# A change to a kernel

A Trainium2 kernel in raw Bass. Each change is traced through the code before it is run; then its result is given, and at the end why.

## The inputs

From the reference program:

~~~python
kernel_name = 'mk_hybrid_d2_jaxref_r8_e9aa1a'
~~~

The reference program's inputs, by name, type and shape:

~~~text
L0_attn_a_x: float32 [8, 512, 128]
L0_attn_a_Wq: float32 [128, 128]
L0_attn_a_bq: float32 [128]
L0_attn_a_Wk: float32 [128, 128]
L0_attn_a_bk: float32 [128]
L0_attn_a_Wv: float32 [128, 128]
L0_attn_a_bv: float32 [128]
L0_attn_a_Wo: float32 [128, 128]
L0_attn_a_bo: float32 [128]
L0_attn_b_W_qkv: float32 [128, 384]
L0_attn_b_u_qkv: float32 [384]
L0_attn_b_sigma_qkv: float32 [1]
L0_attn_b_W_proj: float32 [128, 128]
L0_attn_b_u_proj: float32 [128]
L0_attn_b_sigma_proj: float32 [1]
L0_ffn_Wr: float32 [128, 8]
L0_ffn_W1: float32 [8, 128, 512]
L0_ffn_W2: float32 [8, 512, 128]
L1_attn_a_norm1_w: float32 [128]
L1_attn_a_norm2_w: float32 [128]
L1_attn_a_g_wq: float32 [128, 128]
L1_attn_a_g_kv_down: float32 [128, 32]
L1_attn_a_g_k_up: float32 [32, 32]
L1_attn_a_g_v_up: float32 [32, 32]
L1_attn_a_g_wo: float32 [128, 128]
L1_attn_a_l_wq: float32 [128, 128]
L1_attn_a_l_wk: float32 [128, 32]
L1_attn_a_l_wv: float32 [128, 32]
L1_attn_a_l_wo: float32 [128, 128]
L1_attn_b_Wu: float32 [256, 128]
L1_attn_b_bu: float32 [256]
L1_attn_b_Wv: float32 [256, 128]
L1_attn_b_bv: float32 [256]
L1_attn_b_Wo: float32 [128, 256]
L1_attn_b_bo: float32 [128]
L1_attn_b_zero: float32 [8, 1]
L1_attn_b_pos: float32 [8, 255]
L1_ffn_qweights: int32 [6, 128, 128]
L1_ffn_scales: float32 [6, 128, 8]
L1_ffn_biases: float32 [6, 128]
L1_ffn_lora_a: float32 [6, 32, 128]
L1_ffn_lora_b: float32 [6, 128, 32]
L1_ffn_ln_gamma: float32 [3, 128]
L1_ffn_ln_beta: float32 [3, 128]
~~~

## The kernel

This version passes the check below. Parts that the changes do not touch are left out, as marked.

~~~python
from contextlib import ExitStack
import numpy as np
import concourse.bass as bass
from concourse import mybir
F32 = mybir.dt.float32
BF16 = mybir.dt.bfloat16
FP16 = mybir.dt.float16
I32 = mybir.dt.int32
U32 = mybir.dt.uint32
ALU = mybir.AluOpType
ACT = mybir.ActivationFunctionType
AX = mybir.AxisListType
P = 128
B, S = 8, 512
# ... lines 15 to 26 left out
        self.sem, self.per, self.lead = sem, per, lead
    def at(self, n, c=None):
        c = self.per if c is None else c
        return n * self.per + (self.lead * self.per + c)
# ... lines 31 to 39 left out
    def at(self, n, p, c=None):
        c = self.per if c is None else c
        return n * (self.per // 2) + (self.lead * self.per + c - p * (self.per // 2))
# ... lines 43 to 52 left out
    def counter(self, name, per=1, lead=0):
        self.sems.append(self.ctx.enter_context(self.nc.semaphore(f"{self.name}_{name}")))
        s = Signal(self.sems[-1], per, lead)
        if lead:
            self.credits.append(s)
        return s
# ... lines 59 to 61 left out
        for sem in s.sems if lead else []:
# ... lines 63 to 65 left out
        for sem in self.sems:
# ... lines 67 to 74 left out
def walk(eng, front, back):
    front(0, 0)
    with eng.Fori(0, B // 2 - 1) as i:
        front(i * 2 + 1, 1)
        back(i * 2, 0)
        front(i * 2 + 2, 0)
        back(i * 2 + 1, 1)
    front(B - 1, 1)
    back(B - 2, 0)
    back(B - 1, 1)
# ... lines 85 to 96 left out
class Norm:
    PER = {"layer": 2, "rms": 4, "layer_rms": 4}
    def __init__(self, st, res, eps, kind, second=None, second_steps=0, keep=None, out=None):
        self.res, self.eps, self.kind, self.second, self.also_read = res, eps, kind, second, None
        self.sums = st.sb("bn", [P, 2, T, 6], F32)
# ... lines 102 to 115 left out
    def stats(self, dve, n, p):
        steps = Steps(dve, self.stats_done, n)
        for j in range(T):
            ins = dve.bn_stats(self.sums[:, p, j, :], self.res[:, bass.ds(n * T + j, 1), :].rearrange("p a b -> p (a b)"))
        steps.did(ins)
        steps.settle()
        for j in range(T):
            ins = dve.bn_aggr(self.mv[:, p, j, :], self.sums[:, p, j, :])
        steps.did(ins)
        steps.end()
# ... lines 126 to 155 left out
    def apply(self, dve, n, p, free, free_at):
        dve.wait_ge(self.pool_steps.sem, self.pool_steps.at(n))
        dve.wait_ge(free.sem, free_at)
        dve.wait_ge(self.normed2.sem, self.normed2.at(n - 2))
        if self.also_read is not None:
            dve.wait_ge(self.also_read.sem, self.also_read.at(n - 2))
        for j in range(T):
            x = self.res[:, bass.ds(n * T + j, 1), :].rearrange("p a b -> p (a b)")
            out = self.first_out(n, p, j)
            if self.kind == "rms":
                ins = dve.tensor_scalar(out, x, self.rstd[:, p, j:j + 1], None, ALU.mult)
            else:
                ins = dve.tensor_scalar(out, x, self.mv[:, p, j, 0:1], self.rstd[:, p, j:j + 1],
                                        ALU.subtract, ALU.mult)
        ins.then_inc(self.normed.sem, 1)
    def apply_second(self, act, n, p, free, free_at):
        act.wait_ge(self.normed.sem, self.normed.at(n))
        act.wait_ge(free.sem, free_at)
        for j in range(T):
            ins = act.activation(self.out2[:, p, j, :], self.first_out(n, p, j), ACT.Copy, scale=self.factor[:, p, j:j + 1])
        ins.then_inc(self.normed2.sem, 1)
class Feed:
    def __init__(self, st, k, norm, turned_bank):
        self.norm, self.k, self.bank = norm, k, turned_bank
# ... lines 180 to 182 left out
    def vector(self, dve, n, p):
        self.norm.apply(dve, n, p, self.turned, self.turned.at(n - 2))
        self.norm.stats(dve, n + 1, 1 - p)
# ... lines 186 to 192 left out
    def scalar(self, act, n, p, users, users_at):
# ... lines 194 to 197 left out
        act.activation(self.xT[:, p, :], self.bank, ACT.Copy).then_inc(self.xT_ready.sem, 1)
def linear_attention(nc, k):
    with Stage(nc, "lin") as st:
        norm = Norm(st, k.x, 1e-5, "layer")
        bank = [k.ps[:, i, :] for i in range(8)]
# ... lines 203 to 249 left out
        def _(act):
            def front(n, p):
# ... lines 252 to 258 left out
                act.activation(vone[:, p, :, 0:P], kv_view[:, :, P:2 * P], ACT.Copy).then_inc(v_ready.sem, 1)
            def copy_quotients(n, p):
                act.wait_ge(q_turned.sem, q_turned.at(n))
                act.wait_ge(out_ready.sem, out_ready.at(n - 2))
                act.activation(aT[:, p, :], ps_sum, ACT.Copy).then_inc(aT_ready.sem, 1)
            walk(act, front, copy_quotients)
        @block.tensor
        def _(pe):
# ... lines 267 to 275 left out
            def sums(n, p):
# ... lines 277 to 288 left out
            def output(n, p):
                pe.wait_ge(back_v.sem, back_v.at(n, 3))
                for j in range(T):
                    ins = pe.transpose(ps_sum[:, j * P:(j + 1) * P], quot[:, j, :], k.ident)
                ins.then_inc(q_turned.sem, 1)
                pe.wait_ge(aT_ready.sem, aT_ready.at(n))
                for j in range(T):
                    o = ps_out[:, j * P:(j + 1) * P]
                    pe.matmul(o, aT[:, p, j * P:(j + 1) * P], k.WoT, start=True, stop=False)
                    ins = pe.matmul(o, k.onesb, k.bo_rows, start=False, stop=True)
                ins.then_inc(out_ready.sem, 1)
            def body(n, p, n_back, p_back):
                if n is not None:
                    feed.tensor(pe, n, p)
                if n_back is not None:
                    sums(n_back, p_back)
                if n is not None:
                    project(n, p)
                if n_back is not None:
                    quotient(n_back, p_back)
                    output(n_back, p_back)
# ... lines 310 to 312 left out
        def _(dve):
# ... lines 314 to 358 left out
            norm.stats(dve, 0, 0)
# ... lines 360 to 387 left out
def experts(nc, k, io, name):
    earlier, k.expert_layers = k.expert_layers, k.expert_layers + 1
    with Stage(nc, name) as st:
        row = st.sb("row", [P, 2, T, 2, ROW], F32)
        norm = Norm(st, k.x, 1e-5, "layer")
        bank = [k.ps[:, i, :] for i in range(8)]
# ... lines 394 to 413 left out
        fill_at = st.sb("fill_at", [1, E], I32)
        rounded = st.sb("rounded", [1, E], I32)
        edge_i = st.sb("edge_i", [1, E], I32)
# ... lines 417 to 425 left out
        expert_of = st.sb("expert_of", [1, STEPS], I32)
        tile_of = st.sb("tile_of", [1, STEPS], I32)
# ... lines 428 to 432 left out
        back = st.sb("back", [P, 4, 2, 2 * T, P], F32)
# ... lines 434 to 455 left out
        added = st.counter("added", 2)
# ... lines 457 to 476 left out
        def _(sp):
# ... lines 478 to 500 left out
            for q in range(4):
                for s in range(2):
                    src = k.products[s * NT * P:(s + 1) * NT * P, :].rearrange("(q j p) f -> q p j f", p=P, j=2 * T)[q]
                    sp.dma_start(back[:, q, s, :, :], src).then_inc(read_back[q].sem, 16)
# ... lines 505 to 550 left out
        def _(act):
            def front(n, p):
                feed.scalar(act, n, p, logits_ready, logits_ready.at(n - 2))
            def soft(n, p):
# ... lines 555 to 558 left out
                for s in range(2):
                    ins = act.activation(row[:, p, :, s, 0:P], norm.out[:, p, :, :], ACT.Copy)
# ... lines 561 to 611 left out
        def _(dve):
# ... lines 613 to 654 left out
            norm.stats(dve, 0, 0)
# ... lines 656 to 697 left out
            for q in range(4):
                dve.wait_ge(read_back[q].sem, 32)
                x = k.x[:, 2 * T * q:2 * T * (q + 1), :]
                dve.tensor_tensor(x, back[:, q, 0, :, :], x, ALU.add).then_inc(added.sem, 1)
                dve.wait_ge(added.sem, added.at(q, 1))
                dve.tensor_tensor(x, back[:, q, 1, :, :], x, ALU.add).then_inc(added.sem, 1)
class Plan:
    def __init__(self, per_slot, segs, pitches, pieces):
        self.per_slot, self.chunks, self.segs, self.pitches, self.pieces = per_slot, 4 * per_slot, segs, pitches, pieces
        self.widths = [sum(w for _, _, w in seg) for seg in segs]
        self.last = max(i for i, here in enumerate(pieces) if here)
# ... lines 709 to 722 left out
UNITS2 = 2 * B
def plan(m):
    return LATENT if m < B else NEAR
def chunks_before(m):
    return sum(plan(i).chunks for i in range(m))
def grouped_attention(nc, k, io):
    HEADS = H + KVH
    scale = float(np.float32(HD) ** np.float32(-0.5))
    def need(eng, signal, value):
        if value > 0:
            eng.wait_ge(signal.sem, value)
    with Stage(nc, "grp") as st:
# ... lines 735 to 743 left out
        qkv = st.sb("qkv", [P, 2, T, QKV], F32)
# ... lines 745 to 747 left out
        ss = st.sb("ss", [P, T * HEADS], F32)
        w0 = st.sb("w0", [P, T * HEADS], F32)
        w1 = st.sb("w1", [P, T * HEADS], F32)
# ... lines 751 to 753 left out
        qst = st.sb("qst", [P, 2, 4, S], FP16)
        kst = st.sb("kst", [P, 2, S], FP16)
# ... lines 756 to 762 left out
        sums = [k.ps[:, 4, :], k.ps[:, 5, :]]
        misc = [k.ps[:, 6, :], k.ps[:, 7, :]]
        misc16 = [m.bitcast(FP16) for m in misc]
# ... lines 766 to 770 left out
        normed = st.counter("normed")
        x_turned = st.counter("x_turned")
        xT_ready = st.counter("xT_ready")
        qkv_ready = st.counter("qkv_ready")
        qkv_copied = st.counter("qkv_copied")
# ... lines 776 to 782 stand in the diff
        qk_turned = st.counter("qk_turned", 3)
        stacked = st.counter("stacked", 3)
        scored = st.counter("scored")
        exp_done = st.counter("exp_done")
        kept = st.counter("kept")
# ... lines 788 to 795 left out
        added = st.counter("added")
# ... lines 797 to 822 left out
        def _(pool):
# ... lines 824 to 831 left out
            def power(m, i):
                p = m % 2
                mean, var = mv[:, p, :, 0], mv[:, p, :, 1]
                if i == 0:
                    pool.wait_ge(stats_done.sem, stats_done.at(m))
                    need(pool, qkv_copied, qkv_copied.at(m - 2))
                    need(pool, normed, normed.at(min(m - 2, B - 1)))
                need(pool, powered, powered.at(m, i))
                if m < B:
                    if i == 0:
                        ins = pool.tensor_scalar(tmp[:, :], var, 1e-5, None, ALU.add)
                    elif i == 1:
                        ins = pool.tensor_tensor(rstd[:, p, :], tmp[:, :], minus_half[:, :], ALU.pow)
                    elif i == 2:
                        ins = pool.tensor_tensor(tmp[:, :], var, rstd[:, p, :], ALU.mult)
                    elif i == 3:
                        ins = pool.tensor_tensor(tmp[:, :], tmp[:, :], rstd[:, p, :], ALU.mult)
                    elif i == 4:
# ... lines 850 to 853 left out
                elif i == 0:
                    pool.tensor_tensor(tmp[:, :], mean, mean, ALU.mult).then_inc(powered.sem, 1)
                elif i == 1:
                    pool.tensor_tensor(tmp[:, :], tmp[:, :], var, ALU.add).then_inc(powered.sem, 1)
                elif i == 2:
                    pool.tensor_scalar(tmp[:, :], tmp[:, :], 1e-6, None, ALU.add).then_inc(powered.sem, 1)
                elif i == 3:
                    pool.tensor_tensor(factor[:, p, :], tmp[:, :], minus_half[:, :], ALU.pow).then_inc(powered.sem, 3)
            def odd_half(m, i):
                cos, sin = rope(m)
                xe, xo = halves(qkv[:, m % 2, :, 0:HEADS * HD])
                if i == 0:
                    pool.wait_ge(qkv_copied.sem, qkv_copied.at(m))
                    need(pool, odd, odd.at(m - 1))
                    pool.tensor_tensor(prod[2][:, :, :, :], xe, sin, ALU.mult).then_inc(odd.sem, 1)
                elif i == 1:
                    pool.tensor_tensor(prod[3][:, :, :, :], xo, cos, ALU.mult).then_inc(odd.sem, 1)
                else:
                    pool.wait_ge(odd.sem, odd.at(m, 2))
                    need(pool, unit_ready, unit_ready.at(m - 1))
                    _, ro = halves(rot[:, :, :])
                    pool.tensor_tensor(ro, prod[2][:, :, :, :], prod[3][:, :, :, :], ALU.add).then_inc(odd.sem, 1)
            def high_parts(m):
                pool.wait_ge(unit_ready.sem, unit_ready.at(m))
                need(pool, qk_turned, qk_turned.at(m - 1))
                pool.tensor_copy(parts_of(0, 0), whole(0))
                pool.tensor_copy(parts_of(1, 0), whole(1)).then_inc(high.sem, 1)
            def pad_v(m):
                p = m % 2
                pool.wait_ge(qkv_copied.sem, qkv_copied.at(m))
                need(pool, pv_done, pv_done.at(m - 2))
                for par in range(2):
                    ins = pool.tensor_copy(vpad[:, p, :, par, :, 16 * par:16 * par + HD],
                                           qkv[:, p, :, HEADS * HD:QKV].rearrange("p t (g e) -> p t g e", g=G))
                ins.then_inc(v_padded.sem, 1)
            def keep(m, c):
                s, r = divmod(c, LATENT.per_slot)
                pair, seg = r % 2, r // 2
                e = LATENT.pair(pt[:, s % 2, :], pair, seg)[:, :, 0:P] if seg < 2 else \
                    LATENT.pair(pt[:, s % 2, :], pair, seg).rearrange("p g (b c) -> p (g b) c", b=2)[:, :, 0:P]
                pool.wait_ge(exp_done.sem, chunks_before(m) + c + 1)
                pool.affine_select(e, e, [[0, 2 if seg < 2 else 4], [1, P]], ALU.is_ge, 0.0, 0, -1).then_inc(kept.sem, 1)
# ... lines 896 to 920 stand in the diff
                act.wait_ge(x_turned.sem, x_turned.at(m))
                need(act, qkv_ready, qkv_ready.at(m - 1))
                act.activation(xT[:, :], misc[0], ACT.Copy).then_inc(xT_ready.sem, 1)
            def drain(m, half):
                act.wait_ge(pv_done.sem, pv_done.at(m, 2 * half + 2))
                need(act, sums_turned, sums_turned.at(m - 1))
                act.activation(summed[:, half, :], sums[half], ACT.Copy).then_inc(drained.sem, 1)
            def copy_aT(m):
                act.wait_ge(q_turned.sem, q_turned.at(m))
                need(act, out_ready, out_ready.at(m - 1))
                act.activation(aT[:, :], misc[0], ACT.Copy).then_inc(aT_ready.sem, 1)
            def exponent(m, c):
                at = plan(m)
                s, r = divmod(c, at.per_slot)
                pair, seg = r % 2, r // 2
                w = at.widths[seg]
                if r == 0:
                    need(act, pv_done, pv_done.at(m, s - 1))
# ... lines 939 to 953 stand in the diff
            copy_aT(UNITS2 - 1)
        @block.tensor
        def _(pe):
            def turn_x(m):
                if m < B:
# ... lines 959 to 965 stand in the diff
                ins.then_inc(x_turned.sem, 1)
            def project(m, j):
                W = k.Wg if m < B else k.Wl
                if j == 0:
                    pe.wait_ge(xT_ready.sem, xT_ready.at(m))
                ins = pe.matmul(ps_qkv[:, j, 0:QKV], xT[:, j * P:(j + 1) * P], W[:, :], start=True, stop=True)
                if j == T - 1:
# ... lines 973 to 979 stand in the diff
                            a = (2 * i + s) * 32
                            ins = pe.transpose(misc16[i][:, s * S + j * P:s * S + (j + 1) * P],
                                               quad[:, j, a:a + 32, :].rearrange("p c r -> p (c r)"), ident16[:, :])
                    ins.then_inc(qk_turned.sem, 1)
            def turn_k(m):
                pe.wait_ge(stacked.sem, stacked.at(m, 1))
                for j in range(T):
                    ins = pe.transpose(misc16[0][:, j * P:(j + 1) * P],
                                       quad[:, j, P:P + 32, :].rearrange("p c r -> p (c r)"), ident16[:, :])
                ins.then_inc(qk_turned.sem, 1)
            def scores(m, c):
                at = plan(m)
                p, now = m % 2, chunks_before(m) + c
                s, r = divmod(c, at.per_slot)
                pair, seg = r % 2, r // 2
                if c == 0:
                    pe.wait_ge(stacked.sem, stacked.at(m))
                need(pe, exp_done, now - 1)
                for i, (j, col, w) in enumerate(at.segs[seg]):
                    for b in range(2):
                        g = 2 * pair + b
                        ins = pe.matmul(ring[now % 2][:, b, col:col + w], kst[32 * g:32 * g + 32, p, j * P:(j + 1) * P],
                                        qst[32 * g:32 * g + 32, p, s, j * P:j * P + w], start=(i == 0), stop=True, skip_group_check=True)
# ... lines 1003 to 1006 left out
                ins.then_inc(scored.sem, 1)
            def values(m, s, i):
                at, p, half, par = plan(m), m % 2, s // 2, s % 2
                for n, (j, q, seg, a, w, ready) in enumerate(at.pieces[i]):
                    if m < B:
                        pe.wait_ge(kept.sem, chunks_before(m) + at.per_slot * s + ready)
                    else:
                        pe.wait_ge(exp_done.sem, chunks_before(m) + at.per_slot * s + ready)
                    if i == n == s == 0:
                        pe.wait_ge(v_padded.sem, v_padded.at(m))
                    if i == n == par == 0:
                        need(pe, drained, drained.at(m - 1, half + 1))
                    for g in range(G):
                        ins = pe.matmul(sums[half][32 * g:32 * g + 32, q:q + w], vpad[:, p, j, par, g, :],
# ... lines 1021 to 1023 left out
            def values_at(m, c):
                if m > 0 and c < LAG:
                    s, i = divmod(plan(m - 1).chunks + c - LAG, plan(m - 1).per_slot)
                    values(m - 1, s, i)
                if m < UNITS2 and c >= LAG:
                    s, i = divmod(c - LAG, plan(m).per_slot)
                    values(m, s, i)
            def turn_sums(m):
                pe.wait_ge(qkv_copied.sem, qkv_copied.at(min(m + 2, UNITS2 - 1)))
                need(pe, added, added.at(m - 1))
                for half in range(2):
                    pe.wait_ge(drained.sem, drained.at(m, half + 1))
                    for j in range(T):
                        ins = pe.transpose(misc[half][:, j * P:(j + 1) * P], summed[:, half, j * P:(j + 1) * P], k.ident)
                ins.then_inc(sums_turned.sem, 1)
            def turn_back(m):
                pe.wait_ge(divided.sem, divided.at(m))
                for j in range(T):
                    ins = pe.transpose(misc[0][:, j * P:(j + 1) * P], quotient[:, j, :], k.ident)
                ins.then_inc(q_turned.sem, 1)
            def output(m):
                pe.wait_ge(aT_ready.sem, aT_ready.at(m))
                Wo = k.g_wo if m < B else k.l_wo
                for j in range(T):
                    ins = pe.matmul(misc[1][:, j * P:(j + 1) * P], aT[:, j * P:(j + 1) * P], Wo, start=True, stop=True)
                ins.then_inc(out_ready.sem, 1)
            pe.wait_ge(band_loaded.sem, 32)
            for m in range(2):
# ... lines 1052 to 1072 stand in the diff
                        turn_k(m + 1)
                    if c == at["x"] and m + 2 < UNITS2:
                        turn_x(m + 2)
# ... lines 1076 to 1081 stand in the diff
            turn_back(UNITS2 - 1)
            output(UNITS2 - 1)
        @block.vector
        def _(dve):
            def stats(m):
                p = m % 2
                if m >= B:
                    dve.wait_ge(added.sem, added.at(m - B))
                need(dve, stats_done, stats_done.at(m - 1))
                need(dve, powered, powered.at(m - 2))
                src = of(k.x if m < B else h, m)
                for j in range(T):
                    ins = dve.bn_stats(bn[:, j, :], src[:, j, :])
                ins.then_inc(stats_done.sem, 1)
                dve.wait_ge(stats_done.sem, stats_done.at(m, 1))
                need(dve, normed, normed.at(min(m - 2, B - 1)))
                for j in range(T):
                    ins = dve.bn_aggr(mv[:, p, j, :], bn[:, j, :])
                ins.then_inc(stats_done.sem, 1)
            def apply(m):
                p = m % 2
                dve.wait_ge(powered.sem, powered.at(m, 2))
                src, to = of(k.x, m), of(h, m)
                for j in range(T):
                    ins = dve.tensor_scalar(to[:, j, :], src[:, j, :], mv[:, p, j, 0:1], rstd[:, p, j:j + 1], ALU.subtract, ALU.mult)
                ins.then_inc(normed.sem, 1)
            def copy_xT(m):
                dve.wait_ge(x_turned.sem, x_turned.at(m))
                need(dve, qkv_ready, qkv_ready.at(m - 1))
                dve.tensor_copy(xT[:, :], misc[0]).then_inc(xT_ready.sem, 1)
            def copy_qkv(m):
                p = m % 2
                dve.wait_ge(qkv_ready.sem, qkv_ready.at(m))
                dve.wait_ge(powered.sem, powered.at(m))
                need(dve, v_padded, v_padded.at(m - 2))
                need(dve, odd, odd.at(m - 2))
                for j in range(T):
                    ins = dve.tensor_scalar(qkv[:, p, j, :], ps_qkv[:, j, 0:QKV], factor[:, p, j:j + 1], None, ALU.mult)
                ins.then_inc(qkv_copied.sem, 1)
            def even_half(m):
                cos, sin = rope(m)
                dve.wait_ge(qkv_copied.sem, qkv_copied.at(m))
                need(dve, even, even.at(m - 1))
                xe, xo = halves(qkv[:, m % 2, :, 0:HEADS * HD])
                dve.tensor_tensor(prod[0][:, :, :, :], xe, cos, ALU.mult).then_inc(even.sem, 1)
                dve.tensor_tensor(prod[1][:, :, :, :], xo, sin, ALU.mult).then_inc(even.sem, 1)
                dve.wait_ge(even.sem, even.at(m, 2))
                need(dve, unit_ready, unit_ready.at(m - 1))
                re, _ = halves(rot[:, :, :])
                dve.tensor_tensor(re, prod[0][:, :, :, :], prod[1][:, :, :, :], ALU.subtract).then_inc(even.sem, 1)
            def squares(m):
                need(dve, root, root.at(m - 1))
                x = qkv[:, m % 2, :, 0:HEADS * HD]
                dve.tensor_tensor(sq[:, :, :], x, x, ALU.mult).then_inc(root.sem, 1)
                dve.wait_ge(root.sem, root.at(m, 1))
                dve.tensor_reduce(ss[:, :].rearrange("p (t h) -> p t h", t=T), sq[:, :, :].rearrange("p t (h e) -> p t h e", e=HD),
                                  AX.X, ALU.add).then_inc(root.sem, 1)
                dve.wait_ge(root.sem, root.at(m, 2))
                dve.tensor_scalar(ss[:, :], ss[:, :], 1.0 / HD, 1e-6, ALU.mult, ALU.add).then_inc(root.sem, 1)
# ... lines 1141 to 1154 stand in the diff
                need(dve, low, low.at(m - 1))
                dve.tensor_tensor(unit[:, :, :].rearrange("p t (h e) -> p (t h) e", e=HD),
                                  rot[:, :, :].rearrange("p t (h e) -> p (t h) e", e=HD),
                                  w0[:, :].unsqueeze(2).to_broadcast([P, T * HEADS, HD]), ALU.mult).then_inc(unit_ready.sem, 1)
            def low_parts(m):
                dve.wait_ge(high.sem, high.at(m))
                dve.tensor_tensor(parts_of(0, 1), whole(0), parts_of(0, 0), ALU.subtract)
                dve.tensor_tensor(parts_of(1, 1), whole(1), parts_of(1, 0), ALU.subtract).then_inc(low.sem, 1)
            def stack(m):
                p = m % 2
                need(dve, scored, chunks_before(m - 1) if m else 0)
                for i in range(2):
                    dve.wait_ge(qk_turned.sem, qk_turned.at(m, i + 1))
                    dve.tensor_copy(qst[:, p, 2 * i:2 * i + 2, :].rearrange("p s t -> p (s t)"), misc16[i]).then_inc(stacked.sem, 1)
                dve.wait_ge(qk_turned.sem, qk_turned.at(m))
                dve.tensor_copy(kst[:, p, :], misc16[0][:, 0:S]).then_inc(stacked.sem, 1)
            def drain(m, half):
                dve.wait_ge(pv_done.sem, pv_done.at(m, 2 * half + 2))
                need(dve, sums_turned, sums_turned.at(m - 1))
                dve.tensor_copy(summed[:, half, :], sums[half]).then_inc(drained.sem, 1)
            def divide(m):
                dve.wait_ge(sums_turned.sem, sums_turned.at(m))
                need(dve, q_turned, q_turned.at(m - 1))
# ... lines 1178 to 1186 left out
            def copy_aT(m):
                dve.wait_ge(q_turned.sem, q_turned.at(m))
                need(dve, out_ready, out_ready.at(m - 1))
                dve.tensor_copy(aT[:, :], misc[0]).then_inc(aT_ready.sem, 1)
            def add(m):
                dve.wait_ge(out_ready.sem, out_ready.at(m))
                if m >= B:
                    dve.wait_ge(h_in_x.sem, h_in_x.at(m - B))
                to = flat(of(h if m < B else k.x, m))
                dve.tensor_tensor(to, misc[1], to, ALU.add).then_inc(added.sem, 1)
            stats(0)
            stats(1)
# ... lines 1199 to 1242 stand in the diff
    def __init__(self, nc, name, dt, parts, kv_heads):
        self.dt, self.parts, self.kv_heads = dt, parts, kv_heads
        self.q = nc.dram_tensor(f"{name}_scratch_q", [B, parts * HD, H, S], dt, kind="Internal").ap()
        self.k = nc.dram_tensor(f"{name}_scratch_k", [B, parts * HD, kv_heads, S], dt, kind="Internal").ap()
        self.v = nc.dram_tensor(f"{name}_scratch_v", [B, P, T, kv_heads * HD], F32, kind="Internal").ap()
# ... lines 1248 to 1252 left out
class Stacks:
    def __init__(self, st, parts, kv_heads, dt):
        self.used = parts * (parts + 1) // 2 * HD if parts == 3 else parts * parts * HD
        self.dt, self.kv_heads, self.guard = dt, kv_heads, parts == 3
        self.q = st.sb("qst", [P, 2, H, S], dt)
        self.k = st.sb("kst", [P, 2, kv_heads, S], dt)
# ... lines 1259 to 1273 left out
def soft_project(nc, k, scratch, stacks):
    with Stage(nc, "sproj") as st:
        norm = Norm(st, k.x, 1e-5, "layer")
        bank = [k.ps[:, i, :] for i in range(8)]
# ... lines 1278 to 1320 left out
        def _(act):
            fills = stacks.fill(act, k, filled)
            def back(n, p):
                act.wait_ge(sent.sems[p], sent.at(n - 2, p))
                for which in range(2):
                    act.wait_ge(qk_ready.sem, qk_ready.at(n, which + 1))
                    act.activation(parts[:, p, which, 0, :], ps_qk[which], ACT.Copy).then_inc(high.sem, 1)
                act.wait_ge(v_ready.sem, v_ready.at(n))
                act.activation(v[:, p, :, :], ps_v.rearrange("p (a b) -> p a b", a=T), ACT.Copy).then_inc(v_copied.sem, 1)
                for which in range(2):
                    act.wait_ge(rest_ready.sem, rest_ready.at(n, which + 1))
                    act.activation(parts[:, p, which, 1, :], rest[:, which, :], ACT.Copy).then_inc(middle.sem, 1)
            walk(act, lambda n, p: feed.scalar(act, n, p, v_ready, v_ready.at(n - 2)), back)
# ... lines 1334 to 1350 left out
        def _(dve):
            def back(n, p):
# ... lines 1353 to 1356 left out
            norm.stats(dve, 0, 0)
            walk(dve, lambda n, p: feed.vector(dve, n, p), back)
# ... lines 1359 to 1362 left out
def attend(nc, k, name, scratch, stacks, Wo, guard, local, add_to):
# ... lines 1364 to 1377 left out
    with Stage(nc, name) as st:
        ring = [k.ps[:, 3 * r:3 * r + 3, :].rearrange("p b f -> p (b f)") for r in range(2)]
        exp_ring = [ring[0], ring[0]] if guard else ring
        sums = [k.ps[:, 6, :], k.ps[:, 7, :]]
        turned_max = k.ps[:, 3, :].bitcast(BF16)
        qst, kst, vpad = stacks.q, stacks.k, stacks.vpad
# ... lines 1384 to 1413 left out
        added = st.counter("added", 1, 1)
# ... lines 1415 to 1426 left out
        def _(sp):
            st.credit(sp)
            def load(n, p, half=None):
# ... lines 1430 to 1433 left out
                for row, first, count in q_rows:
                    sp.dma_start(qst[HD * row:HD * (row + count), p, heads, :], q[HD * first:HD * (first + count), heads, :]).then_inc(sem, 16)
                for row, part in k_rows:
                    khs = heads if kvh == H else slice(0, kvh)
                    sp.dma_start(kst[HD * row:HD * row + HD, p, khs, :], kk[HD * part:HD * part + HD, khs, :]).then_inc(sem, 16)
                if guard:
                    sp.dma_start(qst[64:67, p, heads, :], k.zeros[:, heads, :]).then_inc(sem, 16)
# ... lines 1441 to 1443 left out
            def maxima(n, p):
# ... lines 1445 to 1448 left out
                sp.dma_start(qst[64:67, p, :, :], batch_of2(scratch.m, n).rearrange("(a h) t -> a h t", a=3)).then_inc(m_rows.sem, 16)
# ... lines 1450 to 1466 left out
            hold(sp, added.sem, added.at(B - 1))
# ... lines 1468 to 1479 left out
        def _(act):
            def copy_quotients(n):
                act.wait_ge(q_turned.sem, q_turned.at(n))
                act.wait_ge(out_ready.sem, out_ready.at(n - 1))
                act.activation(aT[:, :], sums[0], ACT.Copy).then_inc(a_ready.sem, 1)
            def drain(n, which):
                act.wait_ge(pv_done.sem, pv_done.at(n, 2 * which + 2))
                act.activation(summed[:, which, :], sums[which], ACT.Copy).then_inc(drained.sem, 1)
            def body(n, p, first, last):
                for i in range(H):
# ... lines 1490 to 1497 left out
                    if i == 12:
                        drain(n, 0)
                drain(n, 1)
            batches(act, body, copy_quotients)
        @block.tensor
        def _(pe):
            def first_scores(n, p, h):
# ... lines 1505 to 1509 left out
                for bank, tiles_here in enumerate(CAUSAL_Q):
                    pe.wait_ge(max_done.sem, max_done.at(n, 3 * (h - 1) + bank + 1))
                    for i, at, keys in tiles_here:
                        o = ring[1][:, at:at + keys]
                        pe.matmul(o, qst[:, p, h, i * P:(i + 1) * P], kst[:, p, h, 0:keys], start=True, stop=True)
# ... lines 1515 to 1521 left out
            def exponents(n, p, i):
                pe.wait_ge(exp_done.sem, exp_done.at(n, i if guard else i - 1))
                for j, at, w in segs:
# ... lines 1525 to 1527 left out
                    ins = pe.matmul(o, kst[:, p, i if kvh == H else i % 4, j * P:(j + 1) * P], qst[:, p, i, j * P:j * P + w], start=True, stop=True)
# ... lines 1529 to 1531 left out
            def values(n, p, group, piece):
                if piece == 0:
                    pe.wait_ge(kept.sem, kept.at(n, (4 * group + 4) * (1 if guard else 2)))
                if group == piece == 0:
                    pe.wait_ge(v_padded.sem, v_padded.at(n))
                    pe.wait_ge(a_ready.sem, a_ready.at(n - 1))
                    pe.wait_ge(added.sem, added.at(n - 1))
                j, at, w = segs[piece]
                for g in range(G):
                    ins = pe.matmul(sums[group // 2][32 * g:32 * g + 32, j * P:j * P + w],
# ... lines 1542 to 1545 left out
            def turn_sums(n):
                pe.wait_ge(drained.sem, drained.at(n))
                for which in range(2):
                    for j in range(T):
                        ins = pe.transpose(sums[which][:, j * P:(j + 1) * P], summed[:, which, j * P:(j + 1) * P], k.ident)
                ins.then_inc(sums_turned.sem, 1)
            def turn_back(n):
                pe.wait_ge(divided.sem, divided.at(n))
                for j in range(T):
                    ins = pe.transpose(sums[0][:, j * P:(j + 1) * P], quotient[:, j, :], k.ident)
                ins.then_inc(q_turned.sem, 1)
            def output(n):
                pe.wait_ge(a_ready.sem, a_ready.at(n))
                for j in range(T):
                    ins = pe.matmul(sums[1][:, j * P:(j + 1) * P], aT[:, j * P:(j + 1) * P], Wo, start=True, stop=True)
                ins.then_inc(out_ready.sem, 1)
            def body(n, p, first, last):
# ... lines 1563 to 1565 left out
                for i in range(H):
# ... lines 1567 to 1570 left out
                    if not first and i in (0, 2, 3):
                        {0: turn_sums, 2: turn_back, 3: output}[i](n - 1)
# ... lines 1573 to 1580 left out
            def end(n):
                turn_sums(n)
                turn_back(n)
                output(n)
# ... lines 1585 to 1590 left out
        def _(dve):
            def maximum(n, h):
                for bank, tiles_here in enumerate(CAUSAL_Q):
# ... lines 1594 to 1623 left out
            def add(n):
                dve.wait_ge(out_ready.sem, out_ready.at(n))
                for ins in add_to(dve, n, sums[1]):
                    pass
                ins.then_inc(added.sem, 1)
# ... lines 1629 to 1677 left out
def feed_forward(nc, k, name):
    HALF = B // 2
    UNITS = 3 * HALF
    with Stage(nc, name) as st:
        norm = Norm(st, k.x, 1e-5, "layer")
        bank = [k.ps[:, i, :] for i in range(8)]
# ... lines 1684 to 1688 left out
        sums = st.sb("sums", [P, T, 6], F32)
# ... lines 1690 to 1695 left out
        stats = st.counter("unit_stats", 2 * UNITS, 1)
        power = st.counter("unit_power", 2 * UNITS, 1)
# ... lines 1698 to 1709 left out
        def _(pool):
            norm.setup(pool)
            with pool.Fori(0, 2) as i:
                for b in range(HALF):
                    norm.powers(pool, i * HALF + b, b % 2)
                for u in range(UNITS):
                    hold(pool, stats.sem, stats.at(i, 2 * u + 2))
                    hold(pool, z_ready.sem, z_ready.at(i, u - 1))
                    hold(pool, power.sem, power.at(i, 2 * u))
                    pool.tensor_scalar(pin[:, :], mv[:, u % 2, :, 1], 1e-5, None, ALU.add).then_inc(power.sem, 1)
                    hold(pool, power.sem, power.at(i, 2 * u + 1))
                    pool.tensor_tensor(rstd[:, u % 2, :], pin[:, :], norm.minus_half[:, :], ALU.pow).then_inc(power.sem, 1)
        @block.scalar
        def _(act):
            with act.Fori(0, 2) as i:
                for b in range(HALF):
# ... lines 1726 to 1728 left out
                    act.activation(h[:, b, :], ps_x[b % 2], ACT.Copy).then_inc(h_set.sem, 1)
# ... lines 1730 to 1779 left out
        def _(dve):
            norm.stats(dve, 0, 0)
            norm.stats(dve, 1, 1)
            with dve.Fori(0, 2) as i:
                for b in range(HALF):
                    n = i * HALF + b
                    norm.apply(dve, n, b % 2, turned, turned.at(n - 2))
                    norm.stats(dve, n + 2, b % 2)
                for t in range(UNITS + 2):
                    if t < UNITS:
                        u = t
                        dve.wait_ge(first_ready.sem, first_ready.at(i, u + 1))
                        hold(dve, stats.sem, stats.at(i, 2 * u))
                        for j in range(T):
                            ins = dve.bn_stats(sums[:, j, :], ps_y[u % 4][:, j * P:(j + 1) * P])
                        ins.then_inc(stats.sem, 1)
                        hold(dve, stats.sem, stats.at(i, 2 * u + 1))
                        for j in range(T):
                            ins = dve.bn_aggr(mv[:, u % 2, j, :], sums[:, j, :])
                        ins.then_inc(stats.sem, 1)
                    if 1 <= t <= UNITS:
                        u = t - 1
                        dve.wait_ge(power.sem, power.at(i, 2 * u + 2))
# ... lines 1803 to 1817 left out
def token_mixer(nc, k, name="mix"):
    with Stage(nc, name) as st:
# ... lines 1820 to 1829 left out
        bank = [k.ps[:, i, :] for i in range(8)]
# ... lines 1831 to 1846 left out
        def batches(front, back):
            front(0, 0)
            for n in range(B):
                if n + 1 < B:
                    front(n + 1, (n + 1) % 2)
                back(n, n % 2)
# ... lines 1853 to 1856 left out
        def _(pool):
# ... lines 1858 to 1861 left out
            def back(n, p):
# ... lines 1863 to 1865 left out
            batches(lambda n, p: norm.powers(pool, n, p), back)
# ... lines 1867 to 1878 left out
        def _(pe):
# ... lines 1880 to 1885 left out
            def back(n, p):
# ... lines 1887 to 1894 left out
            batches(front, back)
        @block.vector
        def _(dve):
# ... lines 1898 to 1906 left out
            def back(n, p):
# ... lines 1908 to 1923 left out
            norm.stats(dve, 0, 0)
            batches(lambda n, p: feed.vector(dve, n, p), back)
# ... lines 1926 to 1942 left out
QKV = P + 2 * KVH * HD
class Kept:
    pass
def setup(nc, k, ctx, io):
# ... lines 1947 to 1949 left out
    k.ps = ctx.enter_context(nc.psum_tensor("ps", [P, 8, 512], F32))
# ... lines 1951 to 1956 left out
    k.before = sb("before", [P, P], BF16)[:, :]
# ... lines 1958 to 1969 left out
    w = {name: pack[:, at:at + width] for name, (at, width) in PACK.items()}
    r = {name: rows[:, at:at + width] for name, (at, width) in ROWP.items()}
# ... lines 1972 to 2014 left out
    with Stage(nc, "setup") as st:
# ... lines 2016 to 2019 left out
        q = st.sb("q", [P, 6, P], I32)
# ... lines 2021 to 2030 left out
        ss = st.sb("ss", [P, 2], F32)
# ... lines 2032 to 2064 left out
        def _(pool):
# ... lines 2066 to 2076 left out
            pool.tensor_tensor(rw[:, :], ss[:, :], minus_half[:, :], ALU.pow).then_inc(pool_done.sem, 1)
        @block.scalar
        def _(act):
            act.wait_ge(row_loaded.sem, 16)
            act.wait_ge(rows_clear.sem, 1)
            act.activation(rows[0:1, :], row[:, :], ACT.Copy).then_inc(split.sem, 1)
            act.wait_ge(rests.sem, 1)
            act.activation(part[:, :], rest[:, 0, :], ACT.Copy).then_inc(split.sem, 1)
            act.activation(rows[32:33, :], rest[:, 0, :], ACT.Copy).then_inc(split.sem, 1)
            act.wait_ge(rests.sem, 2)
            act.activation(rows[64:65, :], rest[:, 1, :], ACT.Copy).then_inc(split.sem, 1)
# ... lines 2088 to 2121 left out
        def _(dve):
# ... lines 2123 to 2145 left out
            did(dve.tensor_copy(ss[:, :], k.ps[:, 3, 0:2]))
# ... lines 2147 to 2200 left out
def laid_out(i):
    i = {n: np.asarray(a) for n, a in i.items()}
# ... lines 2203 to 2253 left out
    for n, (_, width) in PACK.items():
# ... lines 2255 to 2277 left out
def kernel(**inputs):
# ... lines 2279 to 2284 left out
    for name, a in laid_out(inputs).items():
# ... lines 2286 to 2292 left out
~~~

## The check

Each version is built for the chip and then run in the instruction-level simulator with its race detector on. The run must end, and the outputs must be finite and agree with the reference within bounds. A version can fail by a data race, a semaphore race, a deadlock, NaN or inf, wrong values, a read of memory that it has not written, or a refusal by the build. The simulator fills memory that was never written with NaN and refuses most reads of bytes that still belong to an earlier tile.

## Change 1, to the kernel above

~~~diff
--- before.py
+++ after.py
@@ -776,7 +776,7 @@
         v_padded = st.counter("v_padded")
         odd = st.counter("odd_steps", 3)
         even = st.counter("even_steps", 3)
-        root = st.counter("root_steps", 13)
+        root = st.counter("root_steps", 10)
         unit_ready = st.counter("unit_ready")
         high = st.counter("high_parts")
         low = st.counter("low_parts")
@@ -896,25 +896,31 @@
             for m in range(2):
                 for i in range(6):
                     power(m, i)
-            for i in range(3):
-                odd_half(0, i)
+            for m in range(2):
+                for i in range(3):
+                    odd_half(m, i)
             pad_v(0)
             high_parts(0)
+            for i in range(6):
+                power(2, i)
             for m in range(UNITS2):
+                near = m >= B
                 for c in range(plan(m).chunks):
-                    if m < B:
+                    if not near:
                         keep(m, c)
-                    if c < 3 and m + 1 < UNITS2:
-                        odd_half(m + 1, c)
+                    if m == 0 and c == 5:
+                        high_parts(1)
                     if c == 5 and m + 1 < UNITS2:
                         pad_v(m + 1)
-                    if 6 <= c < 12 and m + 2 < UNITS2:
-                        power(m + 2, c - 6)
-                    if c == (11, 8)[m // B] and m + 1 < UNITS2:
-                        high_parts(m + 1)
-                    if c == 12 and m >= B:
+                    if 6 <= c < 12 and m + 3 < UNITS2:
+                        power(m + 3, c - 6)
+                    if 12 <= c < 15 and m + 2 < UNITS2:
+                        odd_half(m + 2, c - 12)
+                    if c == 11 and near:
                         x = of(k.x, m)
                         pool.tensor_tensor(x, x, of(h, m), ALU.add).then_inc(h_in_x.sem, 1)
+                    if c == (22, 15)[near] and m + 2 < UNITS2:
+                        high_parts(m + 2)
         @block.scalar
         def _(act):
             def copy_xT(m):
@@ -939,15 +945,30 @@
                 act.wait_ge(scored.sem, chunks_before(m) + c + 1)
                 act.activation(at.pair(pt[:, s % 2, :], pair, seg)[:, :, 0:w], ring[(chunks_before(m) + c) % 2][:, :, 0:w],
                                ACT.Exp, scale=scale).then_inc(exp_done.sem, 1)
+            def stack(m, i):
+                if i < 2:
+                    act.wait_ge(qk_turned.sem, qk_turned.at(m, i + 1))
+                    act.activation(qst[:, m % 2, 2 * i:2 * i + 2, :].rearrange("p s t -> p (s t)"), misc16[i], ACT.Copy).then_inc(stacked.sem, 1)
+                else:
+                    act.wait_ge(qk_turned.sem, qk_turned.at(m))
+                    act.activation(kst[:, m % 2, :], misc16[0][:, 0:S], ACT.Copy).then_inc(stacked.sem, 1)
             for m in range(UNITS2):
                 for c in range(plan(m).chunks):
                     exponent(m, c)
+                    if m >= B and m + 1 < UNITS2:
+                        if c == 1:
+                            act.wait_ge(scored.sem, chunks_before(m))
+                            stack(m + 1, 0)
+                        if c == 2:
+                            stack(m + 1, 1)
+                        if c == 3:
+                            stack(m + 1, 2)
                     if m > B and c == 4:
                         drain(m - 1, 1)
-                    if m > B and c == 7:
+                    if m >= B and c == 5 and m + 2 < UNITS2:
+                        copy_xT(m + 2)
+                    if m > B and c == 10:
                         copy_aT(m - 1)
-                    if m >= B and c == 11 and m + 2 < UNITS2:
-                        copy_xT(m + 2)
                     if m >= B and c == 12:
                         drain(m, 0)
             drain(UNITS2 - 1, 1)
@@ -959,7 +980,10 @@
                     pe.wait_ge(normed.sem, normed.at(m))
                 else:
                     pe.wait_ge(added.sem, added.at(m - B))
-                need(pe, stacked, stacked.at(m - 1))
+                if m == 1:
+                    pe.wait_ge(qkv_copied.sem, qkv_copied.at(0))
+                elif m > 1:
+                    pe.wait_ge(stacked.sem, stacked.at(m - 1))
                 src = of(h, m)
                 for j in range(T):
                     ins = pe.transpose(misc[0][:, j * P:(j + 1) * P], src[:, j, :], k.ident)
@@ -973,7 +997,11 @@
                     ins.then_inc(qkv_ready.sem, 1)
             def turn_q(m):
                 pe.wait_ge(low.sem, low.at(m))
-                need(pe, added, added.at(m - 2))
+                if m == 0:
+                    pe.wait_ge(qkv_copied.sem, qkv_copied.at(1))
+                else:
+                    pe.wait_ge(stacked.sem, stacked.at(m - 1))
+                need(pe, added, added.at(m - 3))
                 for i in range(2):
                     for s in range(2):
                         for j in range(T):
@@ -1052,21 +1080,16 @@
                 turn_x(m)
                 for j in range(T):
                     project(m, j)
-                if m == 0:
-                    turn_q(0)
-                    turn_k(0)
-            AT = {"sums": (5, 5), "back": (10, 8), "out": (12, 9), "q": (15, 11), "k": (17, 12), "x": (18, 13), "qkv": (20, 14)}
+            turn_q(0)
+            turn_k(0)
+            FIRST = {"q": 8, "k": 10, "x": 12, "qkv": 14, "sums": 0, "back": 0, "out": 0}
+            FAR = {"q": 2, "k": 4, "x": 6, "qkv": 8, "sums": 13, "back": 16, "out": 19}
+            BY = {"q": 0, "k": 2, "x": 4, "qkv": 5, "sums": 8, "back": 10, "out": 12}
             for m in range(UNITS2):
-                at = {name: c[m // B] for name, c in AT.items()}
+                at = FIRST if m == 0 else FAR if m < B else BY
                 for c in range(plan(m).chunks):
                     scores(m, c)
                     values_at(m, c)
-                    if c == at["sums"] and m > 0:
-                        turn_sums(m - 1)
-                    if c == at["back"] and m > 0:
-                        turn_back(m - 1)
-                    if c == at["out"] and m > 0:
-                        output(m - 1)
                     if c == at["q"] and m + 1 < UNITS2:
                         turn_q(m + 1)
                     if c == at["k"] and m + 1 < UNITS2:
@@ -1076,6 +1099,12 @@
                     if at["qkv"] <= c < at["qkv"] + 2 and m + 2 < UNITS2:
                         project(m + 2, 2 * (c - at["qkv"]))
                         project(m + 2, 2 * (c - at["qkv"]) + 1)
+                    if c == at["sums"] and m > 0:
+                        turn_sums(m - 1)
+                    if c == at["back"] and m > 0:
+                        turn_back(m - 1)
+                    if c == at["out"] and m > 0:
+                        output(m - 1)
             for c in range(LAG):
                 values_at(UNITS2, c)
             turn_sums(UNITS2 - 1)
@@ -1141,14 +1170,14 @@
             def roots(m):
                 dve.wait_ge(root.sem, root.at(m, 3))
                 need(dve, unit_ready, unit_ready.at(m - 1))
-                dve.tensor_scalar(w0[:, :].bitcast(I32), ss[:, :].bitcast(I32), -0.5, 1597463007.0, ALU.mult, ALU.add).then_inc(root.sem, 1)
-                for i in range(3):
+                dve.tensor_scalar(w0[:, :].bitcast(I32), ss[:, :].bitcast(I32), -0.5, 1595932665.0, ALU.mult, ALU.add).then_inc(root.sem, 1)
+                for i, (a, b) in enumerate(((-0.703952253, 1.68191391), (-0.5, 1.5))):
                     dve.wait_ge(root.sem, root.at(m, 4 + 3 * i))
                     dve.tensor_tensor(w1[:, :], w0[:, :], w0[:, :], ALU.mult).then_inc(root.sem, 1)
                     dve.wait_ge(root.sem, root.at(m, 5 + 3 * i))
-                    dve.scalar_tensor_tensor(w1[:, :], w1[:, :], -0.5, ss[:, :], ALU.mult, ALU.mult).then_inc(root.sem, 1)
+                    dve.scalar_tensor_tensor(w1[:, :], w1[:, :], a, ss[:, :], ALU.mult, ALU.mult).then_inc(root.sem, 1)
                     dve.wait_ge(root.sem, root.at(m, 6 + 3 * i))
-                    dve.scalar_tensor_tensor(w0[:, :], w1[:, :], 1.5, w0[:, :], ALU.add, ALU.mult).then_inc(root.sem, 1)
+                    dve.scalar_tensor_tensor(w0[:, :], w1[:, :], b, w0[:, :], ALU.add, ALU.mult).then_inc(root.sem, 1)
             def units(m):
                 dve.wait_ge(root.sem, root.at(m))
                 dve.wait_ge(odd.sem, odd.at(m))
@@ -1199,44 +1228,53 @@
             apply(0)
             copy_xT(0)
             apply(1)
+            stats(2)
             copy_qkv(0)
             even_half(0)
+            copy_xT(1)
             squares(0)
             roots(0)
             units(0)
+            copy_qkv(1)
             low_parts(0)
             stack(0)
-            copy_xT(1)
-            copy_qkv(1)
-            stats(2)
+            apply(2)
+            stats(3)
+            even_half(1)
+            squares(1)
+            roots(1)
+            units(1)
+            low_parts(1)
             for m in range(UNITS2):
-                if m + 1 < UNITS2:
-                    even_half(m + 1)
-                    squares(m + 1)
-                if 0 < m <= B:
+                if m < B:
+                    stack(m + 1)
+                    if m > 0:
+                        drain(m - 1, 1)
+                    copy_xT(m + 2)
+                if m == B:
                     drain(m - 1, 1)
-                if m + 1 < UNITS2:
-                    roots(m + 1)
+                if m + 2 < UNITS2:
+                    copy_qkv(m + 2)
+                    even_half(m + 2)
+                    squares(m + 2)
                 if m > 0:
                     divide(m - 1)
-                if m + 1 < UNITS2:
-                    units(m + 1)
+                if m + 2 < UNITS2:
+                    roots(m + 2)
                 if 0 < m <= B:
                     copy_aT(m - 1)
+                if m + 2 < UNITS2:
+                    units(m + 2)
                 if m > 0:
                     add(m - 1)
-                if m + 1 < UNITS2:
-                    low_parts(m + 1)
-                    stack(m + 1)
-                if m + 2 < B:
-                    apply(m + 2)
                 if m < B:
                     drain(m, 0)
-                    copy_xT(m + 2)
+                if m + 3 < B:
+                    apply(m + 3)
+                if m + 4 < UNITS2:
+                    stats(m + 4)
                 if m + 2 < UNITS2:
-                    copy_qkv(m + 2)
-                if m + 3 < UNITS2:
-                    stats(m + 3)
+                    low_parts(m + 2)
             divide(UNITS2 - 1)
             add(UNITS2 - 1)
 class Scratch:
~~~

### Trace

1. Hunks in order.
 - `root` goes from 13 to 10 steps.
 - Pool: odd_half, power and high_parts move one unit earlier.
 - ScalarE: a new `stack(m, i)` reads misc16 (banks 6, 7) into qst/kst, and copy_xT/copy_aT move.
 - turn_x and turn_q get new waits (`qkv_copied`, `stacked`, `added.at(m - 3)`).
 - TensorE tables: turn_q, turn_k, turn_x and project now come before turn_sums, turn_back and output in each unit.
 - roots: two Newton steps with new constants.
 - VectorE: the prologue and loop are re-ordered, and copy_qkv(m+2), even_half, squares, roots and units run one unit earlier.

2. `root`: three steps before roots, one seed, then 2×3, gives 3+1+6 = 10. The waits are at 4, 5, 6, then 7, 8, 9, and units waits at 10. The count closes. The operands are fp32 SBUF tiles with immediates of the same instruction form as before. A tuned seed and first step followed by a plain step leave a relative error around 1e-6, which is not suspicious.

3. Power one unit earlier. power(m+3) uses slot (m+1)%2 of factor and rstd. Its step 0 waits `qkv_copied.at(m - 2)`, here copy m+1, the last reader of that factor slot, and `normed.at(min(m - 2, B - 1))`. stats(m+4) overwrites mv slot m%2 after `powered.at(m - 2)`, here power m+2, and `normed`. These slots close.

4. Prologue, by hand.
 - TensorE turn_x(1) waits `qkv_copied.at(0)` = 1. VectorE reaches copy_qkv(0), which waits for power(0) and project(0), then copy_xT(1).
 - project(1) feeds copy_qkv(1), which lets Pool finish odd_half(1). Its last step needs unit_ready(0), already issued before copy_qkv(1).
 - high_parts(0) follows, then low_parts(0), and turn_q(0) waits `qkv_copied.at(1)`. stack(0) follows.
 - low_parts(1) waits for high(1), which Pool gives at m = 0, c = 5. Scores and exponents of unit 0 need only stacked(0), so this proceeds.
 - Pool at c = 12 waits for qkv_copied(2), which needs TensorE at c = 15 of FIRST. The values there depend on kept chunks set by LAG, whose line is left out. The printed lines show no certain cycle.

5. Where does `ps_qkv` live? Its definition is left out, but the printed lines constrain it. `project` writes four QKV-wide fp32 blocks, too much for one bank. The score ring consists of two two-block buffers, sums take banks 4 and 5, and misc takes 6 and 7. `project` waits only for `xT_ready` and nothing about scores or sums, both of which are live around it. turn_sums, which writes `misc[half]`, waits `qkv_copied`; so does the new turn_x(1) and the new turn_q(0). Those waits have no purpose unless `ps_qkv` lies in the misc banks, 6 and 7.

6. Misc traffic at FAR, middle unit m = 3. turn_q(4) at c = 2 waits `stacked.at(3)` and `added.at(1)`, so output(1) in bank 7 has been consumed. turn_k(4) at c = 4 waits the first stack. turn_x(5) at c = 6 waits `stacked.at(4)`, all three copies. project(5) at c = 8, 9 waits xT_ready(5). So far every bank 6/7 reader is waited for.

7. Next is turn_sums(2) at c = 13 of unit 3. Does it wait for copy_qkv(5), the reader of what project(5) wrote at c = 8, 9? Its line is unchanged: `pe.wait_ge(qkv_copied.sem, qkv_copied.at(min(m + 2, UNITS2 - 1)))`. With argument 2 this is `qkv_copied.at(4)` = 5 increments, copies 0 to 4. Copy 5 is the sixth increment. In the old order project(m+2) came at c = 20, after turn_sums(m-1) at c = 5, so m+2 was the newest projection then; now the newest is one further on.

8. Can another wait cover it?
 - `added.at(1)`: add(1) is issued on VectorE in loop m = 2, before copy_qkv(5) in loop m = 3.
 - `drained.at(2, 1)` and `drained.at(2, 2)`: in VectorE loop m = 3 the order is stack(4), `drain(m - 1, 1)`, `copy_xT(m + 2)`, then `copy_qkv(m + 2)`. The drain precedes the copy, so it gives no order.
 - Pool's odd_half(5, 0) at c = 12 waits qkv_copied(5), and keep(3, 13) and later follow it. But TensorE values at c = 13 use a piece lagging by LAG, so they need earlier kept chunks. scores(3, 13) needs only exp_done, and exponents do not wait for kept.
 - VectorE's later stack comes after turn_sums on TensorE.
 Nothing orders the transposes into banks 6 and 7 after copy_qkv(5)'s four tensor_scalar reads.

9. First occurrence: unit 1, FAR. project(3) is at c = 8, 9 and turn_sums(0) at c = 13 waits `qkv_copied.at(2)`. VectorE in loop m = 1 goes on to copy_qkv(3) with only the intervening chunks as timing slack, which is no synchronisation. In BY, project(m+2) is at c = 5, 6 and turn_sums(m-1) at c = 8, with `qkv_copied.at(m + 1)` again; ScalarE's drains there are not behind copy_qkv(m+2) either. Only the last units escape, because no project is issued.

10. Consequence: the Trainium skill's PSUM page says a TensorE write and a VectorE read in one bank × quadrant at once raise a collision and must be guarded by a semaphore. Here the guard counts one copy short. If timing went badly, qkv(3) would also be overwritten before it was copied.

11. Other new accesses, briefly. ScalarE's stack(m+1) for m ≥ B waits `chunks_before(m)` scores, so the qst/kst slot of unit m-1 is free, and `qk_turned` covers its source. The xT copies wait `qkv_ready.at(m - 1)`. The new ScalarE Copy from PSUM to SBUF fp16 is a legal operand pair.

12. Weighing: the possible deadlock through LAG is not shown. The unordered overwrite of `ps_qkv` by turn_sums is present on every schedule from unit 1, and rests on the bank overlap inferred in step 5. The forecast is a data race in PSUM, reported by the race detector before any value comparison.

Verdict before the run: it fails with a data race (chance of passing: 8 in 100).

### Result

The version failed with a data race.

~~~text
PsumBankConflict: PSUM bank conflict (core 0): PE WRITE(ps) and the earlier DVE READ(ps) both use PSUM bank 6, partitions 0-31, and nothing orders them: the earlier instruction is DVE instruction #2055 and engine PE is only synchronized with DVE instructions through #2053.
Prior Instruction I-16608 : DVE TensorScalarPtr out=[dt.float32@grp_qkv_set+960:[[1536, 128], [1, 192]]] in=[dt.float32@ps_set+3328:[[4096, 128], [1, 192]], dt.float32@grp_factor_set+5:[[8, 128], [1, 1]]] op0=AluOpType.mult reverse0=False op1=AluOpType.bypass reverse1=False apply_transpose=False is_tensor_scalar_addr=False is_scalar_tensor_tensor=False is_tensor_tensor_scan=False negate_second_output=False 
Current Instruction I-12890 :  PE Matmult wait:S[grp_drained]>=1 out=[dt.float32@ps_set+3072:[[4096, 128], [1, 128]]] in=[dt.float32@pack_set+3207:[[3679, 128], [1, 128]], dt.float32@grp_summed_set:[[1024, 128], [1, 128]]] start_tensor_calc=True stop_tensor_calc=True is_transpose=True tile_size=(128, 128) tile_position=(0, 0) 
~~~

## Trying a fix

Steps 7 and 9 found it. DVE #2055 reads `ps_set+3328`, bank 6, into `grp_qkv_set+960` with `grp_factor_set+5`: `copy_qkv(3)`, block 1. The PE write at `ps_set+3072` under `grp_drained` >= 1 is `turn_sums(0)`, whose wait must count copy m + 3.

~~~diff
--- before.py
+++ after.py
@@ -1058,5 +1058,5 @@
                     values(m, s, i)
             def turn_sums(m):
-                pe.wait_ge(qkv_copied.sem, qkv_copied.at(min(m + 2, UNITS2 - 1)))
+                pe.wait_ge(qkv_copied.sem, qkv_copied.at(min(m + 3, UNITS2 - 1)))
                 need(pe, added, added.at(m - 1))
                 for half in range(2):
~~~

`turn_sums(m - 1)` now waits for `copy_qkv(m + 2)`, the reader of the newest projection. The new risk is a cycle, but `project(m + 2)` precedes it on TensorE, and VectorE issues that copy before `divide(m - 1)`, the first use of the result. The cap still serves the last units. A second conflict, first reachable in the units from B on where ScalarE stacks, is the main doubt. Chance of passing: 84 in 100.

The patched version passed the check.

The pass confirms that `turn_sums` waited for one copy too few, and shows no cycle from the longer wait in the simulator; the patched version was not run on a chip. The patch cures the fault: the transposes now follow the reads they would overwrite. It gives up only the overlap of `turn_sums`, and of the TensorE work queued behind it, with the newest `copy_qkv`; the change's new schedule stays.

## Why change 1 failed

The message and the PSUM page give the rule: accesses by two engines to one bank and quadrant must be ordered. Before the change, `turn_sums` came at c = 5 and the unit's new projection at c = 20 (c = 14 from unit B on), so the guard covered the newest copy. On a chip an overlap raises PSUM_COLLISION and mostly returns wrong data, and the transposes can also overwrite the unread projection.

The trace in hindsight. Steps 7 to 9 decided it. Step 7 has a false phrase: "so m+2 was the newest projection then". With `turn_sums(m-1)` at c = 5 and `project(m+2)` at c = 20 of unit m, the newest was m+1; m+2 holds only if m is the argument of `turn_sums`. The conclusion survives.

Step 5 placed `ps_qkv` by inference, its definition being left out; the message's read in bank 6 confirms that bank. Step 8's dismissal of the Pool route, and step 4's open deadlock, rest on the left-out LAG. The message settles the first for this pair; the patched version's pass shows no deadlock with the longer wait, in the simulator. The error near 1e-6 in step 2 is an estimate not worked out. Step 8's "exponents do not wait for kept" holds only directly: at `r == 0` `exponent` waits for `pv_done` of an earlier slot, and the `values` of units before B wait for `kept`. The message still shows this pair unordered.

Step 1 is wrong about `copy_qkv(m + 2)`: it stayed in loop m and only moved from near the end to near the start; `even_half`, `squares`, `roots` and `units` did move one unit earlier. Step 4's "need only stacked(0)" is too strong: `scores` also waits for `exp_done`, and `exponent` for `scored`, and for `pv_done` at the start of a slot from s = 2 on in unit 0.

To carry over. When a producer into shared PSUM banks is moved ahead of another writer of those banks, recount the index that the later writer's guard waits for: unless another wait already orders the two, it must cover the copy-out of the newest producer now issued before it.
